# A change to a kernel

A Trainium2 kernel in raw Bass. Each change is traced through the code before it is run; then its result is given, and at the end why.

## The inputs

From the reference program:

~~~python
kernel_name = 'mk_gps_d1_gnn_r8_4cd7d1'
~~~

The reference program's inputs, by name, type and shape:

~~~text
x: float32 [6250, 256]
src: int32 [206250]
dst: int32 [206250]
L0_gnn_W: float32 [256, 256]
L0_gnn_a_l: float32 [1, 4, 64]
L0_gnn_a_r: float32 [1, 4, 64]
L0_mix_t: float32 [4]
L0_mix_w_qkv: float32 [256, 384]
L0_mix_mem_kv: float32 [2, 4, 32, 4]
L0_mix_w_out: float32 [128, 256]
L0_mix_b_out: float32 [256]
L0_mix_g_out: float32 [256]
L0_mix_g_pre: float32 [256]
L0_ffn_Wr: float32 [256, 8]
L0_ffn_br: float32 [8]
L0_ffn_ln_g: float32 [8, 256]
L0_ffn_ln_b: float32 [8, 256]
L0_ffn_W1: float32 [8, 256, 1024]
L0_ffn_b1: float32 [8, 1024]
L0_ffn_W2: float32 [8, 1024, 256]
L0_ffn_b2: float32 [8, 256]
~~~

## The kernel

This version passes the check below. Parts that the changes do not touch are left out, as marked.

~~~python
import concourse.bass as bass
from concourse import mybir
# ... lines 3 to 8 stand in the diff
AX = mybir.AxisListType.X
class Chain:
    def __init__(self, engine, sem):
        self.engine, self.sem, self.base, self.k, self.closed = engine, sem, 0, 0, True
    def turn(self, i, per):
        if self.closed:
            self.start, self.closed = self.base, False
        self.at, self.k, self.per = i * per + self.start, 0, per
        return self
    def straight(self):
        self.start = self.at = self.base
        self.k, self.per, self.closed = 0, None, False
        return self
    def link(self, instruction):
        self.k += 1
        instruction.then_inc(self.sem, 1)
        self.engine.wait_ge(self.sem, self.at + self.k)
    def tick(self, instruction):
        self.k += 1
        instruction.then_inc(self.sem, 1)
        return self.at + self.k
    def need(self, value):
        self.engine.wait_ge(self.sem, value)
    def publish(self, instruction, sem, count):
        instruction.then_inc(sem, 1)
        self.engine.wait_ge(sem, count)
    def done(self, turns):
        assert self.per in (None, self.k), (self.k, self.per)
        self.base, self.closed = self.start + turns * self.k, True
def first_then_rest(engine, turns, body):
    body(0)
    with engine.Fori(1, turns) as i:
        body(i)
def gps_layer_kernel(nc, x, src, dst, gnn_w, gnn_al, gnn_ar, mix_wqkv, mix_mem, mix_wout, mix_bout,
                     mix_gout, mix_gpre, wr, br, ln_g, ln_b, w1, b1, w2, b2, out):
    P = 128
    N, D = x.shape
    E = src.shape[0]
    NT = (N + P - 1) // P
    LAST = N - (NT - 1) * P
    HEADS, HD = gnn_al.shape[1], gnn_al.shape[2]
    HP = HD + 1
    KC = D // P
    EP = 125
    EC = E // EP
    assert EP * EC == E
    GT = 4
    G = GT * P
    UN = 6
    NG = (E + NT * (G - 1)) // G
    TURNS = (NG + UN - 1) // UN
    NG = TURNS * UN
    assert TURNS <= P
    NSLOT = NG * G
    COLBITS = 13
    assert NT * P <= 1 << COLBITS
    PADCOL = NT * P - 1
    PADREC = (P << COLBITS) + PADCOL
    TW = HEADS * HP + 6
    SK = 10
    STURNS = EC // SK
    assert SK * STURNS == EC
    MH, MD, MM = mix_mem.shape[1], mix_mem.shape[2], mix_mem.shape[3]
    HID = MH * MD
    QW = 3 * HID
    NE, FH = w1.shape[0], w1.shape[2]
# ... lines 75 to 79 left out
    slots = nc.dram_tensor("slots", [NSLOT, 1], I32).ap()
    table = nc.dram_tensor("table", [NT * P, TW], FP32).ap()
    top = ExitStack()
    def sem(name):
        return top.enter_context(nc.semaphore(name))
    def sb(stack, name, shape, dt=FP32):
        return stack.enter_context(nc.sbuf_tensor(name, shape, dt))
# ... lines 87 to 92 stand in the diff
        iota_row = sb(top, "iota_row", [P, P])
        iota_i = sb(top, "iota_i", [P, 1], I32)
        iota_p = sb(top, "iota_p", [P, 1])
        ones = sb(top, "ones", [P, P])
        hl = sb(top, "hl", [P, NT, HEADS])
        start_row = sb(top, "start_row", [P, NT])
        block_of = sb(top, "block_of", [1, NG], I32)
        acc = sb(top, "acc", [P, NT, HEADS * HP])
        binning_and_nodes(nc, locals())
        attention(nc, locals())
        experts(nc, locals())
def binning_and_nodes(nc, v):
    P, N, D, E, NT, LAST, HEADS, HD, HP, KC = (v[k] for k in ("P", "N", "D", "E", "NT", "LAST", "HEADS", "HD", "HP", "KC"))
# ... lines 106 to 112 stand in the diff
    with ExitStack() as s:
# ... lines 114 to 127 stand in the diff
        col_i = sb(s, "col_i", [NT, 1], I32)
        col_f = sb(s, "col_f", [NT, 1])
        start_col = sb(s, "start_col", [NT, 1])
        tri = sb(s, "tri", [P, P])
        giota = sb(s, "giota", [NT, NG])
        reached = giota
# ... lines 134 to 145 stand in the diff
                sp.dma_start(rows_i, v["src"].rearrange("(p c) -> p c", p=EP)).then_inc(sl, 16)
                sp.dma_start(cols_i, v["dst"].rearrange("(p c) -> p c", p=EP)).then_inc(sl, 16)
                sp.wait_ge(sc, 1)
                sp.dma_start(slots.rearrange("(p c) o -> p (c o)", p=P), padrec[:]).then_inc(sfill, 16)
# ... lines 150 to 159 left out
            def _(pool):
                pool.memset(padrec[:], PADREC).then_inc(sc, 1)
                pool.iota(iota_row[:], pattern=[[1, P]], base=0, channel_multiplier=0, allow_small_or_imprecise_dtypes=True).then_inc(sc, 1)
# ... lines 163 to 168 left out
            def _(dve):
                c = Chain(dve, sd)
                dve.wait_ge(sc, 7)
                dve.wait_ge(sl, 32)
                c.straight()
                c.link(dve.tensor_copy(iota_p[:], iota_i[:]))
                c.link(dve.tensor_scalar(ident[:], iota_row[:], iota_p[:], None, ALU.is_equal))
# ... lines 176 to 193 stand in the diff
                c.straight()
                c.link(dve.tensor_scalar(groups_i[:], ps_total[:, 0:NT], float(G - 1), None, ALU.add))
                c.link(dve.tensor_single_scalar(groups_i[:], groups_i[:], LG, ALU.logical_shift_right))
                c.link(dve.tensor_copy(groups_f[:], groups_i[:]))
                c.link(dve.tensor_tensor_scan(start_row[:], groups_f[:], zeros[:], 0.0, ALU.add, ALU.add))
                c.link(dve.tensor_tensor(start_row[:], start_row[:], groups_f[:], ALU.subtract))
                c.link(dve.scalar_tensor_tensor(before[:], start_row[0:EP, :], float(G), ps_before[:, 0:NT], ALU.mult, ALU.add))
                c.link(dve.tensor_scalar(col_i[:], ps_col[0:NT, 0:1], float(G - 1), None, ALU.add))
                c.link(dve.tensor_single_scalar(col_i[:], col_i[:], LG, ALU.logical_shift_right))
                c.publish(dve.tensor_copy(col_f[:], col_i[:]), sdv, 2)
                dve.wait_ge(spe, 2)
                c.link(dve.tensor_copy(start_col[:], ps_col[0:NT, 1:2]))
                c.done(1)
# ... lines 207 to 226 stand in the diff
                pe.matmul(ps_col[0:NT, 0:1], counts[:], ones[0:EP, 0:1], start=True, stop=True).then_inc(spe, 1)
                pe.wait_ge(sdv, 2)
# ... lines 229 to 234 stand in the diff
    EP, EC, G, NG, NSLOT, COLBITS, PADREC, SK, STURNS, TW = (v[k] for k in ("EP", "EC", "G", "NG", "NSLOT", "COLBITS", "PADREC", "SK", "STURNS", "TW"))
    MH, MD, MM, HID, QW, BIG, LN_EPS = (v[k] for k in ("MH", "MD", "MM", "HID", "QW", "BIG", "LN_EPS"))
    X, ident, identb, iota_row, iota_i, iota_p, ones, hl, acc = (v[k] for k in ("X", "ident", "identb", "iota_row", "iota_i", "iota_p", "ones", "hl", "acc"))
    sem, sb, pb, slots, table, records, qkv = (v[k] for k in ("sem", "sb", "pb", "slots", "table", "records", "qkv"))
    GW = HEADS * HD
    with ExitStack() as s:
        scratch = acc[:, :, :].rearrange("p a b -> p (a b)")
        used = [0]
        def carve(width):
            at = used[0]
            used[0] += width
            assert used[0] <= NT * HEADS * HP
            return scratch[:, at:at + width]
# ... lines 248 to 285 left out
        p5i = carve(1).bitcast(I32)
# ... lines 287 to 292 left out
        staged = sb(s, "staged", [EP, 2, 2, SK], I32)
        ps_t = [pb(s, f"ps_t{i}", [P, KC, P]) for i in range(2)]
        ps_g = [pb(s, f"ps_g{i}", [P, 512]) for i in range(2)]
        ps_q = [pb(s, f"ps_q{i}", [P, 512]) for i in range(2)]
        ps_c = pb(s, "ps_c", [P, 512])
        ps_m = pb(s, "ps_m", [P, 512])
# ... lines 299 to 303 left out
        S = {n: sem(n) for n in names}
        table_rows = table[:, 0:HEADS * HP].rearrange("(t p) c -> p t c", p=P)
        block = s.enter_context(nc.Block())
        @block.sync
        def _(sp):
            def turn(i, u):
                if not isinstance(i, int) or i > 0:
                    sp.wait_ge(S[f"scattered{u}"], i * 16 * SK)
                j = i * 2 + u
                sp.dma_start(staged[:, u, :, :], records[:, :, bass.ds(j * SK, SK)]).then_inc(S[f"records_staged{u}"], 16)
# ... lines 314 to 321 left out
        def _(pool):
            def turn(i, u):
                pool.wait_ge(S[f"records_staged{u}"], (i + 1) * 16)
                pool.sem_inc(S["records_taken"], 1)
                for k in range(SK):
                    pool.indirect_dma_start(slots, bass.IndirectOffsetOnAxis(staged[:, u, 0, k:k + 1], 0),
                                            staged[:, u, 1, k:k + 1], None).then_inc(S[f"scattered{u}"], 16)
# ... lines 329 to 336 left out
        def _(act):
# ... lines 338 to 396 left out
            def mix_tile(i, u):
# ... lines 398 to 403 left out
                act.activation(junk, ps_g[u][:, 0:D], ACT.Square, accum_out=n2[:, bass.ds(t, 1)]).then_inc(S["act_chain"], 1)
# ... lines 405 to 421 left out
        def _(dve):
# ... lines 423 to 449 left out
            for h in range(MH):
                ins = dve.tensor_scalar(blockm[:, h * MD:(h + 1) * MD], p5.to_broadcast([P, MD]), float(h), MD ** -0.5, ALU.is_equal, ALU.mult)
# ... lines 452 to 454 left out
            def tile(i, u):
# ... lines 456 to 468 left out
                dve.sem_inc(S["mask_made"], 1)
                c.publish(dve.copy_predicated(row_tile[:, u, :, 0:HD], nanmask.bitcast(I32).rearrange("p (h c) -> p h c", h=HEADS),
                                           ps_g[u][:, 0:GW].rearrange("p (h c) -> p h c", h=HEADS)), S["heads_kept"], t + 1)
                for n in range(2):
                    ins = dve.tensor_tensor(prod[:, n * GW:(n + 1) * GW].rearrange("p (h c) -> p h c", h=HEADS), row_tile[:, u, :, 0:HD],
# ... lines 474 to 510 left out
            parts = split.rearrange("p (t c) -> p t c", t=NT).bitcast(BF16)
# ... lines 512 to 543 left out
            with dve.Fori(0, NT) as t:
                c.turn(t, 2)
# ... lines 546 to 549 left out
            c.done(NT)
        @block.tensor
        def _(pe):
            def transposes(t, u):
                pe.wait_ge(S["normed"], t + 1)
                for k in range(KC):
                    ins = pe.transpose(ps_t[u][:, k, :], xn[:, u, k * P:(k + 1) * P], ident[:])
                ins.then_inc(S["transposed"], 1)
            def products(t, u):
# ... lines 559 to 561 left out
                for k in range(KC):
                    ins = pe.matmul(ps_q[u][:, 0:QW], xnt[:, u, k, :], w_all[:, k, GW:GW + QW], start=(k == 0), stop=(k == KC - 1))
                ins.then_inc(S["projected"], 1)
            def tile(i, u):
                t = i * 2 + u
                if not isinstance(i, int) or i > 0:
# ... lines 568 to 577 left out
            pe.transpose(ps_m[:, 0:P], kcol, ident[:]).then_inc(S["k_column_t"], 1)
# ... lines 579 to 581 left out
            pe.transpose(ps_m[0:MM, 256:256 + P], mem_e, ident[:])
            pe.transpose(ps_m[0:MM, 384:384 + P], mem_v, ident[:]).then_inc(S["mem_t"], 1)
            pe.wait_ge(S["mem_t_kept"], 1)
            pe.matmul(ps_c[:, 0:HID + 1], memkt[0:MM, :], memvt[0:MM, :], start=True, stop=False)
            def context(i, u):
                t = i * 2 + u
                pe.wait_ge(S["k_exp"], t + 1)
                pe.matmul(ps_c[:, 0:HID + 1], ktile[:, u, :], qkv[:, bass.ds(t, 1), 2 * HID:3 * HID + 1].rearrange("p a c -> p (a c)"),
                          start=False, stop=isinstance(i, int) and t == NT - 1).then_inc(S["k_used"], 1)
            with pe.Fori(0, NT // 2) as i:
# ... lines 592 to 597 left out
            pe.transpose(ps_m[:, 0:P], ctx_n, ident[:]).then_inc(S["context_t"], 1)
# ... lines 599 to 601 left out
            def mix_tile(i, u):
                t = i * 2 + u
                if not isinstance(i, int) or i > 0:
# ... lines 605 to 607 left out
                pe.transpose(ps_t[u][:, 0, :], qs[:, u, :], ident[:]).then_inc(S["q_t"], 1)
# ... lines 609 to 614 left out
            first_then_rest(pe, NT // 2, mix_pair)
            mix_tile(NT // 2, 0)
def attention(nc, v):
    P, N, D, NT, HEADS, HD, HP, G, GT, NG, UN, TURNS, COLBITS, TW, BIG, FAR = (v[k] for k in (
# ... lines 619 to 625 stand in the diff
    with ExitStack() as s:
        rank_t = sb(s, "rank_t", [TURNS, UN * G], BF16)
        columns = sb(s, "columns", [P, TURNS, TILES], I32)
        maxima = sb(s, "maxima", [P, NT, HEADS])
        left_parts = sb(s, "left_parts", [P, NT, 3, HEADS], BF16)
        pick = sb(s, "pick", [3 * HEADS, HEADS, P], BF16)
        with ExitStack() as s2:
            packed = sb(s2, "packed", [TURNS, UN * G], I32)
            packed_f = sb(s2, "packed_f", [TURNS, UN * G])
            shifted = sb(s2, "shifted", [TURNS, UN * G], I32)
            flat = sb(s2, "flat", [P, TURNS, TILES], I32)
            head_no = sb(s2, "head_no", [3 * HEADS, HEADS, P])
            part_i = sb(s2, "part_i", [P, 1], I32)
            part_f = sb(s2, "part_f", [P, 1])
            left_rest = sb(s2, "left_rest", [P, NT, HEADS])
            ps = [pb(s2, f"ps_slots{i}", [P, 512]) for i in range(UN)]
            loaded, ready, turned, chain, made = (sem(n) for n in ("slots_loaded", "packed_ready", "slots_turned", "slot_chain", "head_numbers"))
            block = s2.enter_context(nc.Block())
            @block.sync
            def _(sp):
                view = slots.rearrange("(i c) o -> i (c o)", i=TURNS)
                sp.dma_start(packed[0:MAIN, :], view[0:MAIN, :]).then_inc(loaded, 16)
                sp.dma_start(packed[MAIN:TURNS, :], view[MAIN:TURNS, :]).then_inc(loaded, 16)
# ... lines 649 to 654 left out
            def _(dve):
                c = Chain(dve, chain)
                c.straight()
                c.link(dve.tensor_single_scalar(part_i[:], iota_i[:], HEADS - 1, ALU.bitwise_and))
                c.link(dve.tensor_copy(part_f[:], part_i[:]))
                dve.wait_ge(made, 1)
                c.link(dve.tensor_scalar(pick[:], head_no[:], part_f[0:3 * HEADS, :], None, ALU.is_equal))
# ... lines 662 to 667 left out
                c.link(dve.tensor_single_scalar(shifted[:], packed[:], COLBITS, ALU.logical_shift_right))
# ... lines 669 to 673 left out
                c.link(dve.tensor_single_scalar(columns[:], flat[:], (1 << COLBITS) - 1, ALU.bitwise_and))
                c.done(1)
            @block.tensor
            def _(pe):
                pe.wait_ge(ready, 1)
                for u in range(UN):
                    for k in range(GT):
                        ins = pe.transpose(ps[u][:, k * TURNS:(k + 1) * TURNS], packed_f[:, (u * GT + k) * P:(u * GT + k + 1) * P],
                                           ident[0:TURNS, 0:TURNS])
                    ins.then_inc(turned, 1)
        with ExitStack() as s2:
            indices = sb(s2, "indices", [P, UN, GT], I32)
# ... lines 686 to 700 left out
            ps_pick = pb(s2, "ps_pick", [P, HEADS, G])
            ps_rank = pb(s2, "ps_rank", [P, G])
            ps_sum = pb(s2, "ps_sum", [P, 512])
            ps_turned = pb(s2, "ps_turned", [P, 2 * G], BF16)
# ... lines 705 to 711 stand in the diff
            block = s2.enter_context(nc.Block())
            def wait(engine, name, value):
                if not isinstance(value, int) or value > 0:
                    engine.wait_ge(S[name], value)
            def turns(engine, step, ahead):
                def turn(i):
                    for u in range(UN):
                        step(i, u)
                for u in range(-ahead, 0):
                    step(0, u)
                turn(0)
                with engine.Fori(1, TURNS - 1) as i:
                    turn(i)
                turn(TURNS - 1)
            def exists(g):
                return not isinstance(g, int) or 0 <= g < NG
            def later(i, u, n):
                return i + (u + n) // UN, (u + n) % UN
            @block.sync
# ... lines 731 to 737 stand in the diff
            def _(pool):
# ... lines 739 to 745 stand in the diff
            @block.scalar
            def _(act):
                def keep_logits(g, u):
# ... lines 749 to 751 left out
                def keep_in_row(g, u):
                    wait(act, "in_row_turned", g + 1)
                    wait(act, "summed", g - 2)
                    act.activation(in_row[:, u % 3, :, :].rearrange("p k r -> p (k r)"), ps_in_row, ACT.Copy).then_inc(S["in_row_kept"], 1)
                def row_masks(g, u):
                    wait(act, "rank_broadcast", g + 1)
                    wait(act, "largest_found", (g - 1) * HEADS)
                    act.activation(far[:, u % 2, :], ps_rank[:], ACT.Abs, bias=far_off[:], scale=FAR).then_inc(S["far_made"], 1)
                    wait(act, "far_made", g + 1)
                    wait(act, "edge_side_done", g - 1)
                    act.activation(in_row_t[:, u % 2, :], far[:, u % 2, :], ACT.Relu, bias=1.0, scale=-1.0).then_inc(S["in_row_t_made"], 1)
                act.wait_ge(S["far_off_made"], 1)
# ... lines 764 to 786 left out
            def _(dve):
# ... lines 788 to 791 left out
                dve.tensor_scalar(far_off[:], iota_p[:], -FAR, None, ALU.mult).then_inc(S["far_off_made"], 1)
                def maximum(g, u, b):
                    for h in range(HEADS):
# ... lines 795 to 801 stand in the diff
                    left = hl[:, bass.ds(b, 1), :].rearrange("p a h -> p (a h)")
                    parts = left_parts[:, bass.ds(b, 1), :, :].rearrange("p a t h -> p (a t) h")
                    so_far = maxima[:, bass.ds(b, 1), :].rearrange("p a h -> p (a h)")
                    new, side = new_max[:, u % 2, :], row_side[:, u % 2]
                    r.turn(g, 6)
                    wait(dve, "edge_side_done", g - 1)
                    dve.tensor_scalar(side[:, :, 0, :], parts, 1.0, None, ALU.mult)
                    wait(dve, "largest_found", (g + 1) * HEADS)
                    n = r.tick(dve.tensor_tensor(bound[:], largest[:], left, ALU.add))
                    yield
                    r.need(n)
                    n = r.tick(dve.scalar_tensor_tensor(bound[:], bound[:], 0.2, bound[:], ALU.mult, ALU.max))
                    yield
                    r.need(n)
                    n = r.tick(dve.tensor_tensor(new, bound[:], so_far, ALU.max))
                    yield
                    r.need(n)
                    n = r.tick(dve.tensor_copy(side[:, 0, 1, :], new))
                    yield
                    r.need(n)
# ... lines 822 to 824 left out
                    n = r.tick(dve.tensor_tensor(new, side[:, 0, 1, :], side[:, 1, 1, :], ALU.add))
                    yield
                    r.need(n)
# ... lines 828 to 831 left out
                    r.tick(dve.tensor_scalar(so_far, new, 1.0, None, ALU.mult))
                    yield
                def edge_steps(g, u):
                    heads = rows[:, u, :, 0:HEADS * HP].rearrange("p k (h c) -> p k h c", h=HEADS)
                    e.turn(g, 3)
                    wait(dve, "edge_side_done", g + 1)
                    n = e.tick(dve.tensor_reduce(edge_side[:].rearrange("p k v h -> p k (v h)"),
                                                 ps_edge.rearrange("p (k t c) -> p k c t", k=GT, t=3), AX, ALU.add))
                    yield
                    e.need(n)
                    wait(dve, "exp_made", g)
                    n = e.tick(dve.tensor_tensor(logit[:], heads[:, :, :, HD], edge_side[:, :, 0, :], ALU.add))
                    yield
                    e.need(n)
                    n = e.tick(dve.scalar_tensor_tensor(logit[:], logit[:], 0.2, logit[:], ALU.mult, ALU.max))
                    yield
                    e.need(n)
# ... lines 849 to 869 left out
                def step(i, u):
                    g = i * UN + u
                    if u == 0 and (not isinstance(g, int) or g > 0):
# ... lines 873 to 904 left out
                c.straight()
# ... lines 906 to 913 left out
            def _(pe):
                def broadcast_rank(i, u):
                    wait(pe, "far_made", i * UN + u)
                    pe.matmul(ps_rank[:], identb[0:TURNS, bass.ds(i, 1)].broadcast_to([TURNS, P]), rank_t[:, u * G:(u + 1) * G],
                              start=True, stop=True).then_inc(S["rank_broadcast"], 1)
                def turn_logits(i, u):
# ... lines 920 to 922 left out
                    wait(pe, "in_row_kept", g - 1)
                    for k in range(GT):
                        ins = pe.transpose(ps_lt[:, k * P:(k + 1) * P], rows[:, u, k, HEADS * HP:TW].bitcast(BF16), identb[:])
                    ins.then_inc(S["logits_turned"], 1)
                def turn_in_row(g, u):
                    wait(pe, "in_row_t_made", g + 1)
                    wait(pe, "in_row_kept", g)
                    wait(pe, "logits_t_kept", g + 1)
                    for k in range(GT):
                        ins = pe.transpose(ps_in_row[:, k * P:(k + 1) * P], in_row_t[:, u % 2, k * P:(k + 1) * P], identb[:])
                    ins.then_inc(S["in_row_turned"], 1)
# ... lines 934 to 938 left out
                def row_to_edge(g, u):
                    wait(pe, "row_side_made", g + 1)
                    wait(pe, "in_row_t_made", g + 1)
                    wait(pe, "logit_made", g)
                    for k in range(GT):
                        ins = pe.matmul(ps_edge[:, k * 6 * HEADS:(k + 1) * 6 * HEADS], in_row_t[:, u % 2, k * P:(k + 1) * P],
                                        row_side[:, u % 2].rearrange("p t v h -> p (t v h)"),
                                        start=True, stop=True)
                    ins.then_inc(S["edge_side_done"], 1)
                def sum_rows(g, u):
                    wait(pe, "messages_made", g + 1)
                    wait(pe, "in_row_kept", g + 1)
                    wait(pe, "last_messages_made", (g + 1) * HEADS * (GT - VT))
                    wait(pe, "acc_added", g)
                    for k in range(GT):
                        ins = pe.matmul(ps_sum[:, 0:HEADS * HP], in_row[:, u % 3, k, :], rows[:, u, k, 0:HEADS * HP],
                                        start=(k == 0), stop=(k == GT - 1))
                    ins.then_inc(S["summed"], 1)
# ... lines 957 to 967 left out
                    if exists(g):
                        sum_rows(g, u)
                turns(pe, step, 3)
# ... lines 971 to 977 stand in the diff
    EG = (2 * NT * P + NE * (SG - 1)) // SG
    EG += EG % 2
    in_slots = nc.dram_tensor("in_slots", [EG * SG, D], FP32).ap()
    out_slots = nc.dram_tensor("out_slots", [EG * SG, D], FP32).ap()
    with ExitStack() as s:
# ... lines 983 to 985 left out
        expert_of = sb(s, "expert_of", [1, EG], I32)
# ... lines 987 to 989 left out
        with ExitStack() as s2:
# ... lines 991 to 1000 left out
            count, before, start, groups_f = (sb(s2, n, [P, NE]) for n in ("f_count", "f_before", "f_start", "f_groups"))
            zero8 = sb(s2, "zero8", [P, NE])
            groups_i = sb(s2, "f_groups_i", [P, NE], I32)
# ... lines 1004 to 1009 left out
            ps_u = [pb(s2, f"ps_u{i}", [P, 512]) for i in range(2)]
            ps_l = [pb(s2, f"ps_l{i}", [P, 512]) for i in range(2)]
            ps_w = pb(s2, "ps_w", [P, 512])
            ps_s = pb(s2, "ps_s", [P, 512])
            names = ("f_loaded", "zeroed", "slots_cleared", "f_chain", "f_moments", "f_sigma", "u_made", "u_turned", "ut_kept", "logits_done",
                     "logits_kept", "logits_shifted", "prob_made", "counted", "count_summed", "weights_turned", "r_made", "router_misc")
            S = {n: sem(n) for n in names}
# ... lines 1017 to 1019 left out
            def _(sp):
# ... lines 1021 to 1029 left out
                assert rows % P == 0
# ... lines 1031 to 1063 left out
            def _(dve):
# ... lines 1065 to 1100 left out
                c.done(NT)
                dve.wait_ge(S["logits_kept"], NT)
                c.straight()
# ... lines 1104 to 1111 left out
                def choose(values, chosen, top):
                    c.link(dve.tensor_reduce(top, values, AX, ALU.max))
                    c.link(dve.tensor_tensor(chosen, values, each(top), ALU.is_equal))
                    c.link(dve.tensor_tensor(chosen, chosen, orders, ALU.mult))
                    c.link(dve.tensor_reduce(red[:], chosen, AX, ALU.max))
                    c.link(dve.tensor_tensor(chosen, each(red[:]), orders, ALU.is_equal))
# ... lines 1118 to 1124 left out
                c.publish(dve.tensor_reduce(count[:], rest[:].rearrange("p t e -> p e t"), AX, ALU.add), S["counted"], 1)
                dve.wait_ge(S["count_summed"], 1)
                c.link(dve.tensor_scalar(groups_i[:], ps_s[:, 16:16 + NE], float(SG - 1), None, ALU.add))
                c.link(dve.tensor_single_scalar(groups_i[:], groups_i[:], SG.bit_length() - 1, ALU.logical_shift_right))
# ... lines 1129 to 1131 left out
                c.link(dve.scalar_tensor_tensor(before[:], start[:], float(SG), ps_s[:, 0:NE], ALU.mult, ALU.add))
                for e in range(NE):
                    ins = dve.tensor_tensor_scan(pos[:, :, e], rest[:, :, e], rest[:, :, e], before[:, e:e + 1], ALU.add, ALU.max)
                c.link(ins)
# ... lines 1136 to 1145 left out
                c.done(1)
            @block.tensor
            def _(pe):
                pe.wait_ge(S["f_loaded"], 96)
                for n in range(2):
                    pe.transpose(ps_w[:, n * NE * KC:(n + 1) * NE * KC], gb_rows[:, n, :], ident[0:NE * KC, 0:NE * KC])
                pe.transpose(ps_w[:, 128:128 + NE * FC], b1_rows[:], ident[0:NE * FC, 0:NE * FC]).then_inc(S["weights_turned"], 1)
                def tile(i, u):
                    t = i * 2 + u
                    pe.wait_ge(S["u_made"], t + 1)
                    if not isinstance(i, int) or i > 0:
                        pe.wait_ge(S["logits_kept"], t - 1)
                    for k in range(KC):
                        ins = pe.transpose(ps_u[u][:, k * P:(k + 1) * P], u_tile[:, u, k * P:(k + 1) * P], ident[:])
                    ins.then_inc(S["u_turned"], 1)
# ... lines 1161 to 1169 left out
                pe.wait_ge(S["counted"], 1)
                pe.matmul(ps_s[:, 0:NE], tri[:], count[:], start=True, stop=True)
                pe.matmul(ps_s[:, 16:16 + NE], ones[:], count[:], start=True, stop=True).then_inc(S["count_summed"], 1)
        with ExitStack() as s2:
# ... lines 1174 to 1180 stand in the diff
                def tile(i, u):
                    t = i * 2 + u
                    tt = bass.ds(t, 1)
                    if not isinstance(i, int) or i > 0:
                        dve.wait_ge(S["d_ready"], t - 1)
                    dve.tensor_scalar(u_tile[:, u, :], X[:, tt, :].rearrange("p a c -> p (a c)"), mean1[:, tt], rstd1[:, tt],
                                      ALU.subtract, ALU.mult).then_inc(S["d_normed"], 1)
                    if not isinstance(i, int) or i > 0:
                        dve.wait_ge(S[f"dispatched{u}"], i * 32)
                    dve.tensor_scalar(slot_tile[:, u, :], slot_of[:, tt, :].rearrange("p a c -> p (a c)"), 1.0, None, ALU.mult)
                    dve.wait_ge(S["d_normed"], t + 1)
                    dve.tensor_scalar(v_tile[:, u, :], u_tile[:, u, :], mean2[:, tt], rstd2[:, tt], ALU.subtract, ALU.mult).then_inc(S["d_ready"], 1)
                def pair(i):
                    tile(i, 0)
                    tile(i, 1)
                first_then_rest(dve, NT // 2, pair)
                tile(NT // 2, 0)
            @block.gpsimd
# ... lines 1199 to 1205 stand in the diff
                with pool.Fori(0, NT // 2) as i:
                    tile(i, 0)
                    tile(i, 1)
                tile(NT // 2, 0)
                pool.wait_ge(S["dispatched0"], 32 * ((NT + 1) // 2))
                pool.wait_ge(S["dispatched1"], 32 * (NT // 2))
        with ExitStack() as s2:
# ... lines 1213 to 1215 left out
            xt = sb(s2, "xt", [P, 2, KC, SG])
            hid = sb(s2, "hid", [P, 2, FC, SG])
            slot_out = sb(s2, "slot_out", [P, 2, ST, D])
# ... lines 1219 to 1225 stand in the diff
                def turn(i):
                    step(i, 0)
                    step(i, 1)
                turn(0)
                with engine.Fori(1, EG // 2 - 1) as i:
                    turn(i)
                turn(EG // 2 - 1)
            def wait(engine, name, value):
                if not isinstance(value, int) or value > 0:
# ... lines 1235 to 1238 left out
            w2_view = w2.rearrange("e (k p) c -> p e k c", p=P)
            @block.sync
            def _(sp):
                def step(i, u):
# ... lines 1243 to 1255 stand in the diff
            def _(act):
                def step(i, u):
                    g = i * 2 + u
                    e = act.value_load(expert_of[0:1, bass.ds(g, 1)], min_val=0, max_val=NE - 1)
                    wait(act, "x_turned", g + 1)
                    wait(act, "hidden_done", (g - 1) * FC)
                    for k in range(KC):
                        ins = act.activation(xt[:, u, k, :], ps_x[u][:, k, :], ACT.Identity, bias=gains[:, 1, bass.ds(e * KC + k, 1)],
                                             scale=gains[:, 0, bass.ds(e * KC + k, 1)])
                    ins.then_inc(S["xt_made"], 1)
                    wait(act, "out_done", g - 1)
                    for f in range(FC):
                        wait(act, "hidden_done", g * FC + f + 1)
# ... lines 1269 to 1288 left out
            def _(pe):
                def turn_slots(i, u):
                    wait(pe, f"slots_in{u}", i * 16 + 16)
                    wait(pe, "xt_made", i * 2 + u - 1)
                    for k in range(KC):
                        for j in range(ST):
                            ins = pe.transpose(ps_x[u][:, k, j * P:(j + 1) * P], slot_in[:, u, j, k * P:(k + 1) * P], ident[:])
                    ins.then_inc(S["x_turned"], 1)
                turn_slots(0, 0)
                def step(i, u):
# ... lines 1299 to 1301 left out
                    wait(pe, "xt_made", g + 1)
                    for f in range(FC):
                        wait(pe, "gelu_done", g * FC + f - 1)
                        for k in range(KC):
                            ins = pe.matmul(ps_h[f % 2][:, 0:SG], w1_sb[:, u, k, f * P:(f + 1) * P], xt[:, u, k, :], start=(k == 0), stop=(k == KC - 1))
                        ins.then_inc(S["hidden_done"], 1)
                    if not isinstance(g, int) or g + 1 < EG:
# ... lines 1309 to 1312 left out
                    for j in range(ST):
                        for f in range(FC):
                            pe.matmul(ps_y[u][:, j, :], hid[:, u, f, j * P:(j + 1) * P], w2_sb[:, u, f, :], start=(f == 0), stop=False)
                        ins = pe.matmul(ps_y[u][:, j, :], ones[0:1, :], b2row[0:1, bass.ds(e * D, D)], start=False, stop=True)
                    ins.then_inc(S["out_done"], 1)
                turns(pe, step)
        with ExitStack() as s2:
            CB = 4
# ... lines 1321 to 1327 stand in the diff
                if not isinstance(value, int) or value > 0:
                    engine.wait_ge(S[name], value)
            def turns(engine, step):
                def turn(i):
                    for u in range(CB):
                        step(i, u)
                first_then_rest(engine, TURNS, turn)
                for u in range(NT - TURNS * CB):
                    step(TURNS, u)
            @block.scalar
            def _(act):
                def step(i, u):
                    wait(act, f"c_in{u}", i * 32)
                    act.activation(slot_tile[:, u, :], slot_of[:, bass.ds(i * CB + u, 1), :].rearrange("p a c -> p (a c)"), ACT.Copy).then_inc(S[f"c_staged{u}"], 1)
                turns(act, step)
            @block.gpsimd
            def _(pool):
# ... lines 1345 to 1351 stand in the diff
            @block.vector
            def _(dve):
                def step(i, u):
                    t = i * CB + u
                    xt_ = X[:, bass.ds(t, 1), :].rearrange("p a c -> p (a c)")
                    wait(dve, f"c_in{u}", i * 32 + 32)
                    dve.scalar_tensor_tensor(xt_, y[:, u, 0, :], weight[:, bass.ds(t, 1), 0], xt_, ALU.mult, ALU.add).then_inc(S["c_chain"], 1)
                    dve.wait_ge(S["c_chain"], t + 1)
                    dve.scalar_tensor_tensor(xt_, y[:, u, 1, :], weight[:, bass.ds(t, 1), 1], xt_, ALU.mult, ALU.add).then_inc(S["combined"], 1)
                turns(dve, step)
            @block.sync
            def _(sp):
                n = 0
                for t0 in range(0, NT - 1, 8):
                    m = min(8, NT - 1 - t0)
                    sp.wait_ge(S["combined"], t0 + m)
                    sp.dma_start(out[t0 * P:(t0 + m) * P, :].rearrange("(t p) f -> p t f", p=P), X[:, t0:t0 + m, :]).then_inc(S["stored"], 16)
                    n += 16
                sp.wait_ge(S["combined"], NT)
                sp.dma_start(out[(NT - 1) * P:N, :], X[0:LAST, NT - 1, :]).then_inc(S["stored"], 16)
                sp.wait_ge(S["stored"], n + 16)
# ... lines 1373 to 1393 left out
~~~

## The check

Each version is built for the chip and then run in the instruction-level simulator with its race detector on. The run must end, and the outputs must be finite and agree with the reference within bounds. A version can fail by a data race, a semaphore race, a deadlock, NaN or inf, wrong values, a read of memory that it has not written, or a refusal by the build. The simulator fills memory that was never written with NaN and refuses most reads of bytes that still belong to an earlier tile. The race detector takes semaphore waits and drains, with what follows from them, as order. Queue order serves between TensorE's matmuls and transposes, except in the row-tile case below; on another engine it does not order a compute instruction's write after an earlier compute instruction's read, whatever the distance. It also counts as data races, when nothing orders them, two engines on one PSUM bank and 32-partition quadrant, reads included; two matmuls from different row tiles of one tiling mode into one bank and quadrant; and two Pool instructions in which different Q7 cores both read or both write the same 16 partitions, the cores being counted from each operand's start partition. A wait on an engine's compute instruction covers its earlier compute instructions. Most reads of SBUF or PSUM bytes last written under another tensor's name are refused, padding included.

## Change 1, to the kernel above

~~~diff
--- before.py
+++ after.py
@@ -3,6 +3,7 @@
 from contextlib import ExitStack
 FP32 = mybir.dt.float32
 BF16 = mybir.dt.bfloat16
+FP16 = mybir.dt.float16
 I32 = mybir.dt.int32
 ALU = mybir.AluOpType
 ACT = mybir.ActivationFunctionType
@@ -87,6 +88,7 @@
     def pb(stack, name, shape, dt=FP32):
         return stack.enter_context(nc.psum_tensor(name, shape, dt))
     with top:
+        waits_passed = sem("waits_passed")
         X = sb(top, "X", [P, NT, D])
         ident = sb(top, "ident", [P, P])
         identb = sb(top, "identb", [P, P], BF16)
@@ -106,7 +108,7 @@
     EP, EC, G, NG, NSLOT, COLBITS, PADREC, SK, STURNS, TW = (v[k] for k in ("EP", "EC", "G", "NG", "NSLOT", "COLBITS", "PADREC", "SK", "STURNS", "TW"))
     MH, MD, MM, HID, QW, BIG, LN_EPS = (v[k] for k in ("MH", "MD", "MM", "HID", "QW", "BIG", "LN_EPS"))
     X, ident, identb, iota_row, iota_i, iota_p, ones, hl, start_row, block_of, acc = (v[k] for k in ("X", "ident", "identb", "iota_row", "iota_i", "iota_p", "ones", "hl", "start_row", "block_of", "acc"))
-    sem, sb, pb, slots, table = v["sem"], v["sb"], v["pb"], v["slots"], v["table"]
+    sem, sb, pb, slots, table, waits_passed = v["sem"], v["sb"], v["pb"], v["slots"], v["table"], v["waits_passed"]
     x = v["x"]
     LG = G.bit_length() - 1
     PAIR = MM
@@ -114,14 +116,21 @@
         records = sb(s, "records", [EP, 2, EC], I32)
         qkv = sb(s, "qkv", [P, NT, QW + 1])
         lists = acc[0:EP, :, :].rearrange("p a b -> p (a b)")
-        def edge_list(n, dt=FP32):
-            view = lists[:, n * EC:(n + 1) * EC]
-            return view if dt == FP32 else view.bitcast(dt)
+        def edge_list(n, dt):
+            view = lists[:, n * EC:(n + 1) * EC].bitcast(dt)
+            return view if dt == I32 else view.rearrange("p (u e) -> p u e", u=2)
         rows_i, cols_i, bins_i = (edge_list(n, I32) for n in range(3))
-        bin_f, mask, scan, rank = (edge_list(n) for n in range(3, 7))
-        part = edge_list(0)
+        masks, parts, scan_and_bin = (edge_list(n, FP16) for n in range(3, 6))
+        his = edge_list(0, FP16)
+        scan, bin_h = scan_and_bin[:, 0, :], scan_and_bin[:, 1, :]
+        assert EC <= 2048 and NT < P
+        HALF = 512
+        assert NSLOT // HALF <= 2048
         counts = sb(s, "counts", [EP, NT])
         before = sb(s, "before", [EP, NT])
+        before_i, half_i = (sb(s, n, [EP, NT], I32) for n in ("before_i", "half_i"))
+        before_hi, before_lo = (sb(s, n, [EP, NT]) for n in ("before_hi", "before_lo"))
+        ident_h, ident_half = (sb(s, n, [EP, EP], FP16) for n in ("ident_h", "ident_half"))
         groups_i = sb(s, "groups_i", [P, NT], I32)
         groups_f = sb(s, "groups_f", [P, NT])
         zeros = sb(s, "zeros", [P, NT])
@@ -134,12 +143,14 @@
         padrec = sb(s, "padrec", [P, NSLOT // P], I32)
         block_f = sb(s, "block_f", [1, NG])
         sl, sc, sd, spe, sdv, sfill = (sem(n) for n in ("edges_loaded", "constants_made", "list_chain", "counts_summed", "counts_ready", "slots_filled"))
+        parts_made, parts_added, bases_made, bases_added = (sem(n) for n in ("parts_made", "parts_added", "bases_made", "bases_added"))
         x_loaded = sem("x_loaded")
         with ExitStack() as s2:
             ps_before = pb(s2, "ps_before", [EP, 512])
             ps_total = pb(s2, "ps_total", [P, 512])
             ps_col = pb(s2, "ps_col", [P, 512])
             ps_block = pb(s2, "ps_block", [P, 512])
+            ps_slot = pb(s2, "ps_slot", [EP, 2048])
             block = s2.enter_context(nc.Block())
             @block.sync
             def _(sp):
@@ -176,18 +187,33 @@
                 c.link(dve.tensor_copy(identb[:], ident[:]))
                 c.link(dve.tensor_scalar(tri[:], iota_row[:], iota_p[:], None, ALU.is_gt))
                 c.link(dve.tensor_single_scalar(bins_i, rows_i, 7, ALU.logical_shift_right))
-                c.link(dve.tensor_copy(bin_f, bins_i))
+                c.link(dve.tensor_copy(bin_h, bins_i))
+                c.link(dve.tensor_copy(ident_h[:], ident[0:EP, 0:EP]))
+                c.link(dve.tensor_scalar(ident_half[:], ident[0:EP, 0:EP], float(HALF), None, ALU.mult))
                 c.link(dve.tensor_scalar(bins_i, rows_i, P - 1, COLBITS, ALU.bitwise_and, ALU.logical_shift_left))
                 c.link(dve.tensor_tensor(records[:, 1, :], bins_i, cols_i, ALU.bitwise_or))
-                c.link(dve.memset(rank, 0.0))
-                c.link(dve.memset(counts[:], 0.0))
                 c.link(dve.memset(start_row[:], 0.0))
                 c.link(dve.memset(qkv[:, :, QW:QW + 1], 1.0))
                 c.done(1)
-                with dve.Fori(0, NT) as b:
-                    c.turn(b, 1)
-                    c.link(dve.tensor_scalar(mask, bin_f, iota_row[0:EP, bass.ds(b, 1)], None, ALU.is_equal, ALU.add,
-                                             accum_out=counts[:, bass.ds(b, 1)]))
+                c.straight()
+                c.link(dve.tensor_scalar(masks[:, 0, :], bin_h, iota_row[0:EP, 0:1], None, ALU.is_equal))
+                c.done(1)
+                def rank_edges(b, u):
+                    c.turn(b, 2)
+                    counted = c.tick(dve.tensor_tensor_scan(scan, masks[:, u, :], masks[:, u, :], 0.0, ALU.add, ALU.max))
+                    next_mask = c.tick(dve.tensor_scalar(masks[:, 1 - u, :], bin_h, iota_row[0:EP, bass.ds(b + 1, 1)], None, ALU.is_equal))
+                    c.need(counted)
+                    if not isinstance(b, int) or b >= 2:
+                        dve.wait_ge(parts_added, b - 1)
+                    dve.tensor_tensor(parts[:, u, :], scan, masks[:, u, :], ALU.mult).then_inc(parts_made, 1)
+                    dve.tensor_scalar(counts[:, bass.ds(b, 1)], scan[:, EC - 1:EC], 1.0, None, ALU.mult)
+                    c.need(next_mask)
+                rank_edges(0, 0)
+                rank_edges(1, 1)
+                with dve.Fori(1, NT // 2) as i:
+                    rank_edges(i * 2, 0)
+                    rank_edges(i * 2 + 1, 1)
+                rank_edges(NT - 1, 0)
                 c.done(NT)
                 dve.nop().then_inc(sdv, 1)
                 dve.wait_ge(spe, 1)
@@ -207,20 +233,48 @@
                 c.straight()
                 c.publish(dve.tensor_scalar(reached[:], giota[:], start_col[:], None, ALU.is_ge), sdv, 3)
                 c.done(1)
-                with dve.Fori(0, NT) as b:
-                    c.turn(b, 4)
-                    c.link(dve.tensor_scalar(mask, bin_f, iota_row[0:EP, bass.ds(b, 1)], None, ALU.is_equal))
-                    c.link(dve.tensor_tensor_scan(scan, mask, mask, before[:, bass.ds(b, 1)], ALU.add, ALU.max))
-                    c.link(dve.tensor_tensor(part, scan, mask, ALU.mult))
-                    c.link(dve.tensor_tensor(rank, rank, part, ALU.add))
-                c.done(NT)
+                c.straight()
+                c.link(dve.tensor_copy(before_i[:], before[:]))
+                c.link(dve.tensor_single_scalar(half_i[:], before_i[:], HALF.bit_length() - 1, ALU.logical_shift_right))
+                c.link(dve.tensor_copy(before_hi[:], half_i[:]))
+                c.link(dve.tensor_single_scalar(half_i[:], before_i[:], HALF - 1, ALU.bitwise_and))
+                c.link(dve.tensor_copy(before_lo[:], half_i[:]))
+                dve.wait_ge(parts_added, NT)
+                def spread_base(b, u):
+                    if not isinstance(b, int) or b >= 2:
+                        dve.wait_ge(bases_added, b - 1)
+                    at = bass.ds(b, 1)
+                    dve.tensor_scalar(his[:, u, :], bin_h, iota_row[0:EP, at], before_hi[:, at], ALU.is_equal, ALU.mult)
+                    dve.tensor_scalar(masks[:, u, :], bin_h, iota_row[0:EP, at], before_lo[:, at], ALU.is_equal, ALU.mult).then_inc(bases_made, 1)
+                spread_base(0, 0)
+                spread_base(1, 1)
+                with dve.Fori(1, NT // 2) as i:
+                    spread_base(i * 2, 0)
+                    spread_base(i * 2 + 1, 1)
+                spread_base(NT - 1, 0)
+                c.done(1)
                 dve.wait_ge(spe, 3)
                 c.straight()
-                c.link(dve.tensor_scalar(records[:, 0, :], rank, -1.0, None, ALU.add))
+                dve.wait_ge(bases_added, NT)
+                c.link(dve.tensor_scalar(records[:, 0, :], ps_slot[:, 0:EC], -1.0, None, ALU.add))
                 c.link(dve.tensor_scalar(block_of[:], ps_block[0:1, 0:NG], -1.0, None, ALU.add))
                 c.done(1)
             @block.tensor
             def _(pe):
+                def add(weights, values, start, stop):
+                    for c0 in range(0, EC, 512):
+                        c1 = min(c0 + 512, EC)
+                        ins = pe.matmul(ps_slot[:, c0:c1], weights, values[:, c0:c1], start=start, stop=stop)
+                    return ins
+                def add_rank(b, u, start=False):
+                    pe.wait_ge(parts_made, b + 1)
+                    add(ident_h[:], parts[:, u, :], start, False).then_inc(parts_added, 1)
+                add_rank(0, 0, start=True)
+                add_rank(1, 1)
+                with pe.Fori(1, NT // 2) as i:
+                    add_rank(i * 2, 0)
+                    add_rank(i * 2 + 1, 1)
+                add_rank(NT - 1, 0)
                 pe.wait_ge(sdv, 1)
                 pe.matmul(ps_before[:, 0:NT], tri[0:EP, 0:EP], counts[:], start=True, stop=True)
                 pe.matmul(ps_total[:, 0:NT], ones[0:EP, :], counts[:], start=True, stop=True)
@@ -229,6 +283,16 @@
                 pe.matmul(ps_col[0:NT, 1:2], tri[0:NT, 0:NT], col_f[:], start=True, stop=True).then_inc(spe, 1)
                 pe.wait_ge(sdv, 3)
                 pe.matmul(ps_block[0:1, 0:NG], ones[0:NT, 0:1], reached[:], start=True, stop=True).then_inc(spe, 1)
+                def add_base(b, u, stop=False):
+                    pe.wait_ge(bases_made, b + 1)
+                    add(ident_half[:], his[:, u, :], False, False)
+                    add(ident_h[:], masks[:, u, :], False, stop).then_inc(bases_added, 1)
+                add_base(0, 0)
+                add_base(1, 1)
+                with pe.Fori(1, NT // 2) as i:
+                    add_base(i * 2, 0)
+                    add_base(i * 2 + 1, 1)
+                add_base(NT - 1, 0, stop=True)
         nodes(nc, {**v, **locals()})
 def nodes(nc, v):
     P, N, D, E, NT, LAST, HEADS, HD, HP, KC = (v[k] for k in ("P", "N", "D", "E", "NT", "LAST", "HEADS", "HD", "HP", "KC"))
@@ -619,7 +683,7 @@
         "P", "N", "D", "NT", "HEADS", "HD", "HP", "G", "GT", "NG", "UN", "TURNS", "COLBITS", "TW", "BIG", "FAR"))
     X, ident, identb, iota_row, iota_i, iota_p, ones, hl, block_of, acc = (v[k] for k in (
         "X", "ident", "identb", "iota_row", "iota_i", "iota_p", "ones", "hl", "block_of", "acc"))
-    sem, sb, pb, slots, table = v["sem"], v["sb"], v["pb"], v["slots"], v["table"]
+    sem, sb, pb, slots, table, waits_passed = v["sem"], v["sb"], v["pb"], v["slots"], v["table"], v["waits_passed"]
     TILES = UN * GT
     VT = GT // 2
     MAIN = TURNS // 16 * 16
@@ -705,7 +769,7 @@
             ps_row_side = pb(s2, "ps_row_side", [P, 512])
             ps_lt, ps_in_row, ps_edge = ps_turned[0:3 * HEADS, 0:G], ps_turned[:, G:2 * G], ps_row_side[:, 0:GT * 6 * HEADS]
             names = ([f"indices_staged{u}" for u in range(UN)] + [f"gathered{u}" for u in range(UN)] +
-                     ["indices_taken", "staging_passed", "far_off_made", "maximum_passed", "rank_broadcast", "far_made", "in_row_t_made", "in_row_turned", "in_row_kept",
+                     ["far_off_made", "rank_broadcast", "far_made", "in_row_t_made", "in_row_turned", "in_row_kept",
                       "logits_turned", "logits_t_kept", "picked", "largest_found", "edge_chain", "row_chain", "finish_chain", "row_side_made", "delta_made",
                       "scale_made", "edge_side_done", "logit_made", "exp_made", "messages_made", "last_messages_made", "parts_cleared", "summed", "acc_scaled", "acc_added"])
             S = {n: sem(n) for n in names}
@@ -731,7 +795,7 @@
             def _(sp):
                 def step(i, u):
                     wait(sp, f"gathered{u}", i * 16 * GT)
-                    sp.sem_inc(S["staging_passed"], 1)
+                    sp.sem_inc(waits_passed, 1)
                     sp.dma_start(indices[:, u, :], columns[:, bass.ds(i, 1), u * GT:(u + 1) * GT].rearrange("p a k -> p (a k)")).then_inc(S[f"indices_staged{u}"], 16)
                 turns(sp, step, 0)
             @block.gpsimd
@@ -739,7 +803,7 @@
                 def step(i, u):
                     wait(pool, f"indices_staged{u}", i * 16 + 16)
                     wait(pool, "summed", (i - 1) * UN + u + 1)
-                    pool.sem_inc(S["indices_taken"], 1)
+                    pool.sem_inc(waits_passed, 1)
                     for k in range(GT):
                         pool.indirect_dma_start(rows[:, u, k, :], None, table, bass.IndirectOffsetOnAxis(indices[:, u, k:k + 1], 0)).then_inc(S[f"gathered{u}"], 16)
                 turns(pool, step, 0)
@@ -795,7 +859,7 @@
                         wait(dve, "picked", g * HEADS + h + 1)
                         if h == 0:
                             wait(dve, "far_made", g + 1)
-                        dve.sem_inc(S["maximum_passed"], 1)
+                        dve.sem_inc(waits_passed, 1)
                         dve.tensor_tensor_reduce(masked[:, h, :], ps_pick[:, h, :], far[:, u % 2, :], 1.0, -BIG, ALU.subtract, ALU.max,
                                                  largest[:, h:h + 1]).then_inc(S["largest_found"], 1)
                 def row_steps(g, u, b):
@@ -971,7 +1035,7 @@
 def experts(nc, v):
     P, N, D, NT, LAST, KC, NE, FH, FC, LN_EPS = (v[k] for k in ("P", "N", "D", "NT", "LAST", "KC", "NE", "FH", "FC", "LN_EPS"))
     X, ident, identb, iota_row, iota_i, iota_p, ones = (v[k] for k in ("X", "ident", "identb", "iota_row", "iota_i", "iota_p", "ones"))
-    sem, sb, pb = v["sem"], v["sb"], v["pb"]
+    sem, sb, pb, waits_passed = v["sem"], v["sb"], v["pb"], v["waits_passed"]
     w1, w2, wr, br, b1, b2, ln_g, ln_b, out = (v[k] for k in ("w1", "w2", "wr", "br", "b1", "b2", "ln_g", "ln_b", "out"))
     SG = 256
     ST = SG // P
@@ -1174,7 +1238,7 @@
             u_tile = sb(s2, "d_u", [P, 2, D])
             v_tile = sb(s2, "d_v", [P, 2, D])
             slot_tile = sb(s2, "d_slot", [P, 2, 2], I32)
-            S = {n: sem(n) for n in ("d_normed", "d_ready", "d_taken", "dispatched0", "dispatched1")}
+            S = {n: sem(n) for n in ("d_normed", "d_ready", "dispatched0", "dispatched1")}
             block = s2.enter_context(nc.Block())
             @block.vector
             def _(dve):
@@ -1199,7 +1263,7 @@
             def _(pool):
                 def tile(i, u):
                     pool.wait_ge(S["d_ready"], i * 2 + u + 1)
-                    pool.sem_inc(S["d_taken"], 1)
+                    pool.sem_inc(waits_passed, 1)
                     for n in range(2):
                         pool.indirect_dma_start(in_slots, bass.IndirectOffsetOnAxis(slot_tile[:, u, n:n + 1], 0), v_tile[:, u, :],
                                                 None).then_inc(S[f"dispatched{u}"], 16)
@@ -1219,7 +1283,7 @@
             ps_x = [pb(s2, f"ps_x{i}", [P, KC, SG]) for i in range(2)]
             ps_h = [pb(s2, f"ps_h{i}", [P, 512]) for i in range(2)]
             ps_y = [pb(s2, f"ps_y{i}", [P, ST, D]) for i in range(2)]
-            S = {n: sem(n) for n in ("w1_in0", "w1_in1", "w2_in0", "w2_in1", "slots_in0", "slots_in1", "sp_passed", "x_turned", "xt_made", "hidden_done",
+            S = {n: sem(n) for n in ("w1_in0", "w1_in1", "w2_in0", "w2_in1", "slots_in0", "slots_in1", "x_turned", "xt_made", "hidden_done",
                                      "gelu_done", "out_done", "out_kept", "slots_out0", "slots_out1")}
             block = s2.enter_context(nc.Block())
             def turns(engine, step):
@@ -1243,13 +1307,13 @@
                     g = i * 2 + u
                     e = sp.value_load(expert_of[0:1, bass.ds(g, 1)], min_val=0, max_val=NE - 1)
                     wait(sp, "x_turned", g - 1)
-                    sp.sem_inc(S["sp_passed"], 1)
+                    sp.sem_inc(waits_passed, 1)
                     sp.dma_start(slot_in[:, u, :, :], in_view[:, bass.ds(g, 1), :, :].rearrange("p a j c -> p (a j) c")).then_inc(S[f"slots_in{u}"], 16)
                     wait(sp, "hidden_done", (g - 1) * FC)
-                    sp.sem_inc(S["sp_passed"], 1)
+                    sp.sem_inc(waits_passed, 1)
                     sp.dma_start(w1_sb[:, u, :, :], w1_view[:, bass.ds(e, 1), :, :].rearrange("p a k f -> p (a k) f")).then_inc(S[f"w1_in{u}"], 16)
                     wait(sp, "out_done", g - 1)
-                    sp.sem_inc(S["sp_passed"], 1)
+                    sp.sem_inc(waits_passed, 1)
                     sp.dma_start(w2_sb[:, u, :, :], w2_view[:, bass.ds(e, 1), :, :].rearrange("p a k c -> p (a k) c")).then_inc(S[f"w2_in{u}"], 16)
                 turns(sp, step)
             @block.scalar
@@ -1321,7 +1385,7 @@
             slot_all = sb(s2, "c_slot", [P, NT, 2], I32)
             slot_tile = sb(s2, "c_slots", [P, CB, 2], I32)
             y = sb(s2, "c_y", [P, CB, 2, D])
-            S = {n: sem(n) for n in ["c_chain", "c_taken", "combined", "c_ready", "stored"] + [f"c_staged{u}" for u in range(CB)] + [f"c_in{u}" for u in range(CB)]}
+            S = {n: sem(n) for n in ["c_chain", "combined", "c_ready", "stored"] + [f"c_staged{u}" for u in range(CB)] + [f"c_in{u}" for u in range(CB)]}
             block = s2.enter_context(nc.Block())
             TURNS = NT // CB
             def wait(engine, name, value):
@@ -1345,7 +1409,7 @@
                 def step(i, u):
                     wait(pool, f"c_staged{u}", i + 1)
                     wait(pool, "combined", (i - 1) * CB + u + 1)
-                    pool.sem_inc(S["c_taken"], 1)
+                    pool.sem_inc(waits_passed, 1)
                     for n in range(2):
                         pool.indirect_dma_start(y[:, u, n, :], None, out_slots, bass.IndirectOffsetOnAxis(slot_tile[:, u, n:n + 1], 0)).then_inc(S[f"c_in{u}"], 16)
                 turns(pool, step)
~~~

### Trace

1. Hunks in order.
   - FP16 name added.
   - `waits_passed` semaphore added at top and passed down.
   - `edge_list` now gives fp16 halves over `acc`: `his` on list 0, `masks` on 3, `parts` on 4, `scan`/`bin_h` on 5. New small SBUF tensors are `before_i`, `half_i`, `before_hi`, `before_lo`, `ident_h`, `ident_half`.
   - Four semaphores added (`parts_made`, `parts_added`, `bases_made`, `bases_added`), plus `ps_slot` [EP, 2048].
   - Vector setup: `bin_h`, `ident_h` and `ident_half` built; memsets of `rank` and `counts` dropped.
   - Counting loop replaced by `rank_edges`.
   - Ranking loop replaced by `spread_base`; records now read `ps_slot`.
   - Tensor engine gets `add_rank` and `add_base`.
   - Later phases: `indices_taken`, `staging_passed`, `maximum_passed`, `d_taken`, `sp_passed`, `c_taken` replaced by `waits_passed`.

2. PSUM space. `ps_slot` holds 2048 fp32 per partition, 8 KiB or four banks. With `ps_before`, `ps_total`, `ps_col` and `ps_block` that makes eight banks, exactly the 16 KiB. Each matmul in `add` covers at most 512 columns from a multiple of 512, so it stays in one bank. The space closes.

3. Accumulation flags. `add_rank(0, 0, start=True)` starts each bank once; every later call passes `start=False`. The matmuls in between go to other banks, and a start clears only its own bank's bits (the Trainium skill, "PSUM — Partial Sum Buffer"). Both operands are fp16. The partial sums survive until `stop=True` at b = NT-1.

4. Arithmetic. Old rank at a matching edge: `before` + running count. New: count + 512*hi + lo. The count is at most EC <= 2048, hi <= 2048 and lo <= 511, each exact in fp16, and 512 is exact too. Non-matching bins contribute 0. Numbers agree. The mask of bin b+1 reads `iota_row` up to column NT, allowed by `NT < P`.

5. Aliasing. `his` covers `rows_i`. Its last reader is the linked `tensor_scalar(bins_i, rows_i, ...)`, long before `spread_base`. `records` is its own tensor. `masks` is rewritten in `spread_base` only after `parts_added >= NT`, which implies all of `parts` was made. This one is covered.

6. Chain arithmetic in `rank_edges`. Turn b has `at = start + 2b`; scan ticks to at+1, the next mask to at+2. `c.done(NT)` finds per = k = 2, base = start + 2NT. Counts match for b = 0, 1, a middle 40, and NT-1. The last call with u = 0 needs NT odd, which the existing `tile(NT // 2, 0)` pattern also shows.

7. Question: what orders the write of `scan` in turn 1 after its readers in turn 0? Turn 0 issues: scan (at+1), next mask into `masks[:, 1]` (at+2), wait at+1, `tensor_tensor(parts[:, 0], scan, masks[:, 0])` with `parts_made`, the copy of `scan[:, EC-1:EC]` into `counts`, wait at+2.
   - The wait for at+2 names the mask instruction, which stands before the multiply and the copy, so it covers neither.
   - Turn 1 begins with `tensor_tensor_scan(scan, masks[:, 1, :], ...)`, overwriting `scan`. No wait lies between.
   - Vector never waits on `parts_made`. `parts_added` is awaited from b = 2 only, with value b-1: at b = 2 value 1, covering the multiply of b = 0. It comes after that turn's scan was issued anyway.
   - Under the check, Vector queue order does not order a write after an earlier read. Multiply 0 reads `scan` and scan 1 writes it: unordered.

8. The same for masks. Turn 1's next mask writes `masks[:, 0]`, still read by multiply 0, again with no wait on it. In a middle turn b = 40 (u = 0), the scan writes `scan` while multiply 39 has only `parts_made = 40` pending, which only the tensor engine waits for. The fault repeats each turn.

9. Question: is `counts` complete when the tensor engine reads it? The old loop linked each write, so the retained `dve.nop().then_inc(sdv, 1)` came after a completion wait. Now the copy into `counts[:, NT-1]` has no increment, and the last wait (`next_mask`) concerns an earlier instruction. The nop runs on the sequencer and is not a completion signal (the Trainium skill, "PSUM — Partial Sum Buffer"). The tensor engine has waited for `parts_made >= NT`, but the copy comes after that multiply. So `pe.matmul(ps_before[:, 0:NT], ..., counts[:])` reads column NT-1 with nothing ordering it after the write. This is a second race.

10. `parts` and `spread_base`. Turn b writes `parts[:, u]` after `parts_added >= b-1`, so matmul b-2 has read it; good. In `spread_base`, `his` then `masks` are written and `bases_made` sits on the latter, covering the former; the reuse waits `bases_added >= b-1`. Good.

11. Deadlock. The tensor engine consumes all NT parts before `sdv` 1. Vector needs `parts_added` only two turns back. Then `sdv` 1 to 3 and `spe` proceed, and bases follow after `spe` 3 in the tensor queue. Vector's `spread_base` waits `bases_added` after having issued `sdv` 3, so the tensor engine passes `ps_block`. No cycle.

12. `waits_passed` is incremented by several engines, but no printed line waits on it, so no wait can be met wrongly. The four semaphores in the slots phase of `binning_and_nodes` have one incrementing engine each.

13. Build. The fp16 operands lie in SBUF, and Vector reads `ps_slot` as its only PSUM tensor input. Whether the builder objects to an fp16 scan output, the Trainium skill does not say; no printed line shows a refusal.

14. Weighing: the unordered overwrite of `scan` in turn 1 is met first and is present on every schedule as a missing order. The `counts` read behind the nop follows. Values would probably be right in queue order, so the forecast is a data race report.

Verdict before the run: it fails with a data race (chance of passing: 6 in 100).

### Result

The version failed with a data race.

~~~text
RaceCondition: Single-core race (core 0)
WRITE(acc) without proper synchronization with prior op READ(acc) which is DVE instruction #16, but this WRITE is only synchronized with DVE instructions through #15.
Prior Instruction I-110 : DVE TensorTensor wait:S[list_chain]>=14 out=[dt.float16@acc_set+13200:[[25480, 125], [1, 1650]]] in=[dt.float16@acc_set+16500:[[25480, 125], [1, 1650]], dt.float16@acc_set+9900:[[25480, 125], [1, 1650]]] op=AluOpType.mult  update:S[parts_made]++1
Current Instruction I-113 : DVE TensorScalarPtr wait:S[list_chain]>=15 out=[dt.float16@acc_set+16500:[[25480, 125], [1, 1650]]] in=[dt.float16@acc_set+11550:[[25480, 125], [1, 1650]], 0, dt.float16@acc_set+11550:[[25480, 125], [1, 1650]]] op0=AluOpType.add reverse0=False op1=AluOpType.max reverse1=False apply_transpose=False is_tensor_scalar_addr=False is_scalar_tensor_tensor=True is_tensor_tensor_scan=True negate_second_output=False  update:S[list_chain]++1
~~~

## Trying a fix

Steps 7 to 9 found this. I-110, Vector's #16, is turn 0's multiply reading `scan`; I-113 is turn 1's scan overwriting it. `list_chain` 15 belongs to the next mask, #15, so the multiply and the `counts` copy stand uncovered.

~~~diff
--- before.py
+++ after.py
@@ -200,13 +200,12 @@
                 c.done(1)
                 def rank_edges(b, u):
-                    c.turn(b, 2)
+                    c.turn(b, 3)
                     counted = c.tick(dve.tensor_tensor_scan(scan, masks[:, u, :], masks[:, u, :], 0.0, ALU.add, ALU.max))
-                    next_mask = c.tick(dve.tensor_scalar(masks[:, 1 - u, :], bin_h, iota_row[0:EP, bass.ds(b + 1, 1)], None, ALU.is_equal))
+                    c.tick(dve.tensor_scalar(masks[:, 1 - u, :], bin_h, iota_row[0:EP, bass.ds(b + 1, 1)], None, ALU.is_equal))
                     c.need(counted)
                     if not isinstance(b, int) or b >= 2:
                         dve.wait_ge(parts_added, b - 1)
                     dve.tensor_tensor(parts[:, u, :], scan, masks[:, u, :], ALU.mult).then_inc(parts_made, 1)
-                    dve.tensor_scalar(counts[:, bass.ds(b, 1)], scan[:, EC - 1:EC], 1.0, None, ALU.mult)
-                    c.need(next_mask)
+                    c.link(dve.tensor_scalar(counts[:, bass.ds(b, 1)], scan[:, EC - 1:EC], 1.0, None, ALU.mult))
                 rank_edges(0, 0)
                 rank_edges(1, 1)
~~~

The linked copy ends each turn with a wait at `at + 3`, which also covers the multiply and the next mask. Both buffers are then free, and `counts` is complete before the nop. Each turn makes three increments, matching `c.turn(b, 3)` and `c.done(NT)`. No wait on another engine is added, so no cycle arises. The remaining risk is a hidden fault in `spread_base` or the fp16 sums, whose ordering and exactness hold when recounted. Chance of passing: 90 in 100.

The patched version passed the check.

The run confirms that the check passes once the turn ends on the linked `counts` copy; the patched version was not run on a chip. The patch cures the fault and gives up only the overlap of a turn's multiply and copy with the next turn's scan, which a single `scan` buffer does not allow. Its parts for `scan`, `masks` and `counts` were not tested alone. "Each turn makes three increments" holds for `list_chain`; the multiply's increment of `parts_made` is a fourth.

## Why change 1 failed

The deciding rule comes from the check: Vector queue order does not order a write after an earlier read, and a wait on one of its compute instructions covers, of Vector's compute instructions, only that one and those before it. Before the change, `c.link` in both loops waited for each instruction before the next was issued, so every reader of a reused buffer had finished.

Harm on a chip is unclear. The Trainium skill says in "VectorE: DVE Perf Modes" that an instruction that is not held can start before the earlier one has finished; what it measures there is stale reads after writes.

The trace in hindsight. The forecast of the trace was right, and step 7 decided it with its remark that the wait for at+2 "covers neither" the multiply nor the copy. Step 11 is false in "Vector needs `parts_added` only two turns back": Vector also executes `dve.wait_ge(parts_added, NT)` before `spread_base`. Its no-cycle conclusion still holds, since the tensor engine adds all NT parts before it waits for `sdv`.

The masks overwrite of step 8 and the `counts` read behind the nop of step 9 were not reported by the run. Both are absent from the patched version, where `c.link` completes the copy before the next turn and before `dve.nop()`. The passing run settles the fp16 scan doubt of step 13 for build and simulator.

To carry over. When the linked steps of a loop on Vector, or on another engine whose queue order does not order a write after an earlier read, become ticks and a scratch buffer is reused each turn, check that a wait or a drain between the buffer's last reader and its next write covers that reader. The wait may be on that engine's compute instruction at or after the reader, or on another engine's increment that itself follows from the reader's completion. A wait on an instruction issued before that reader does not cover it.
